# A change to a kernel

A Trainium2 kernel in raw Bass. Each change is traced through the code before it is run; then its result is given, and at the end why.

## The inputs

The reference program's inputs, by name, type and shape:

~~~text
x: float32 [6250, 512]
src: int32 [100000]
dst: int32 [100000]
node_vec1: float32 [6250, 1]
L0_gnn_W1: float32 [512, 8]
L0_gnn_b1: float32 [8]
L0_gnn_gamma: float32 [8]
L0_gnn_beta: float32 [8]
L0_gnn_W2: float32 [8, 512]
L0_gnn_b2: float32 [512]
L0_ffn_w_gate: float32 [1408, 512]
L0_ffn_w_up: float32 [1408, 512]
L0_ffn_w_down: float32 [512, 1408]
L1_gnn_alpha: float32 []
L1_gnn_W: float32 [512, 512]
L1_gnn_b: float32 [512]
L1_ffn_switch_w: float32 [16, 512]
L1_ffn_switch_b: float32 [16]
L1_ffn_expert_w: float32 [16, 512, 512]
L1_ffn_expert_b: float32 [16, 512]
~~~

## The kernel

This version passes the check below. Parts that the changes do not touch are left out, as marked.

~~~python
import concourse.bass as bass
from concourse import mybir
from contextlib import ExitStack
F32 = mybir.dt.float32
F32R = mybir.dt.float32r
BF16 = mybir.dt.bfloat16
F16 = mybir.dt.float16
I32 = mybir.dt.int32
I16 = mybir.dt.int16
U32 = mybir.dt.uint32
ALU = mybir.AluOpType
ACT = mybir.ActivationFunctionType
AX = mybir.AxisListType.X
ds = bass.ds
P = 128
# ... lines 16 to 23 left out
EP = 112
C = EB * EP
U = 20
# ... lines 27 to 29 left out
CU = -(-C // U)
CV = C // V
CX = C + U - 1
BY_U = -(-(1 << 16) // U)
assert all(n * BY_U >> 16 == n // U for n in range(C + 2 * U))
Q = 4
CQ = C // Q
FAR = NT * P
H = 8
H3 = 3 * H
# ... lines 40 to 58 left out
    def step(self, ins):
        ins.then_inc(self.sem, 1)
        if self.i is None:
            self.n += 1
            self.eng.wait_ge(self.sem, self.n)
        else:
            self.k += 1
            self.eng.wait_ge(self.sem, self.i * self.per + (self.start + self.k))
def bc(ap, shape):
    return ap.to_broadcast(list(shape))
def wait_alone(eng, sem, value, fence):
    eng.wait_ge(sem, value)
    eng.sem_inc(fence, 1)
def gather_units(nc, pool, table, srcT, msg, landed, msg_ready):
    def arrived(u):
        pool.wait_ge(landed[u % 2], (u // 2 + 1) * V * 16)
        pool.sem_inc(msg_ready, V // VS)
    for u in range(CV):
        for c in range(u * V, (u + 1) * V):
            nc.gpsimd.indirect_dma_start(msg[:, c, :], None, table,
                                         bass.IndirectOffsetOnAxis(ap=srcT[:, c:c + 1], axis=0)).then_inc(landed[u % 2], 16)
        if u > 0:
            arrived(u - 1)
    arrived(CV - 1)
def tile_range(eng, ranges, t, rows):
    top = {0: (0, C - 1), 1: (1, CU + 1), 2: (1, C // VS + U // VS), 3: (0, NT * (CU + 1))}
    return [eng.value_load(ranges[0:1, j, ds(t, 1)], min_val=top[j][0], max_val=top[j][1]) for j in rows]
def chunk_at(nc, first, b, k, size):
    at = nc.s_assert_within(first + b * U + k, 0, CX - size, skip_runtime_bounds_check_because=
                            "first + units * U <= CX, as block A computes the ranges")
    return ds(at, size)
def build_unit(nc, dve, t, ranges, dstT, tiota, onehot, msg, rest, mstage, split, ready, used, msg_ready):
    c0, units, rows, before = tile_range(dve, ranges, t, (0, 1, 2, 3))
    with dve.Fori(0, units) as b:
        dve.wait_ge(msg_ready, rows + b * (U // VS))
        dve.wait_ge(used, before + b + 1)
        at = chunk_at(nc, c0, b, 0, U)
        hi, mid, lo = (mstage[:, :, j * H:(j + 1) * H] for j in range(3))
        nc.vector.tensor_copy(hi, msg[:, at, :]).then_inc(split, 1)
        dve.wait_ge(split, (before + b) * 3 + 1)
        nc.vector.tensor_tensor(rest[:], msg[:, at, :], hi, ALU.subtract).then_inc(split, 1)
        dve.wait_ge(split, (before + b) * 3 + 2)
# ... lines 101 to 107 stand in the diff
    units, before = tile_range(pe, ranges, t, (1, 3))
    nc.tensor.matmul(acc, identb[:], zerob[:, 0:H3], start=True, stop=False)
    with pe.Fori(0, units) as b:
        pe.wait_ge(ready, before + b + 1)
        for k in range(U):
            last = nc.tensor.matmul(acc, onehot[:, k, :], mstage[:, k, :], start=False, stop=False)
        last.then_inc(used, 1)
    return nc.tensor.matmul(acc, identb[:], zerob[:, 0:H3], start=False, stop=True)
def sum_columns(nc, pe, t, ranges, own, mstage, identb, zerob, acc, onehot, ready, used):
    units, before = tile_range(pe, ranges, t, (1, 3))
    for j in range(COLS):
        nc.tensor.matmul(acc[j * HX:(j + 1) * HX, :], own if j == 0 else zerob[:], identb[:], start=True, stop=False)
    with pe.Fori(0, units) as b:
        pe.wait_ge(ready, before + b + 1)
        for k in range(U):
            j = k % COLS
            last = nc.tensor.matmul(acc[j * HX:j * HX + H3, :], mstage[:, k, :], onehot[:, k, :], start=False, stop=False)
        last.then_inc(used, 1)
    for j in range(COLS):
        last = nc.tensor.matmul(acc[j * HX:(j + 1) * HX, :], zerob[:], identb[:], start=False, stop=True)
    return last
GROUPS = ((0, 1, 2, 3), (4, 5, 6))
def groups(loop, part):
    def run(steps, body, g):
        ks = GROUPS[g]
        for step, j in steps:
            if j is None:
# ... lines 135 to 192 left out
def program(nc, x, src, dst, node_vec, W1, b1, gamma, beta, W2, b2, w_gate, w_up, w_down,
            alpha, Wg, bg, switch_w, switch_b, expert_w, expert_b, out):
    with ExitStack() as whole:
        def sb(ctx, name, shape, dt):
            return ctx.enter_context(nc.sbuf_tensor(name, shape, dt))
        def pb(ctx, name, shape, dt):
            return ctx.enter_context(nc.psum_tensor(name, shape, dt))
# ... lines 200 to 223 left out
        iota = sb(whole, "iota", [P, P], F32)
# ... lines 225 to 239 left out
        with ExitStack() as ctx:
# ... lines 241 to 273 left out
            pT = [pb(ctx, f"pT{i}", [P, D], F32) for i in range(2)]
            pH = pb(ctx, "pH", [P, 512], F32)
            pD = pb(ctx, "pD", [P, 512], F32)
            pL = [pb(ctx, f"pL{i}", [P, 512], F32) for i in range(2)]
# ... lines 278 to 306 left out
            def _(pool):
# ... lines 308 to 314 left out
                nc.gpsimd.iota(iota[:], [[1, P]], base=0, channel_multiplier=0,
                               allow_small_or_imprecise_dtypes=True)
                nc.gpsimd.iota(cid[:, 0, :], [[1, EB]], base=1, channel_multiplier=EB,
                               allow_small_or_imprecise_dtypes=True)
                nc.gpsimd.iota(cid[:, 1, :], [[-1, EB]], base=1000, channel_multiplier=-EB,
# ... lines 320 to 322 left out
            def _(dve):
# ... lines 324 to 336 left out
                tiles = bc(iota[0:EP, 0:NT].unsqueeze(1), full)
                own.step(nc.vector.tensor_tensor(pres[:, 0], bc(mm[:, 0, :].unsqueeze(2), full), tiles, ALU.is_le))
                own.step(nc.vector.tensor_tensor(pres[:, 1], bc(mm[:, 1, :].unsqueeze(2), full), tiles, ALU.is_ge))
                own.step(nc.vector.tensor_tensor(pres[:, 2], pres[:, 0], pres[:, 1], ALU.mult))
                for j in range(2):
                    own.step(nc.vector.tensor_tensor(pres[:, 0], pres[:, 2], bc(cid[:, j, :].unsqueeze(2), full), ALU.mult))
# ... lines 343 to 361 left out
                own.step(nc.vector.tensor_scalar_min(r[2], r[2], float(C - 1)))
                own.step(nc.vector.tensor_sub(r[3], r[0], r[2]))
                own.step(nc.vector.tensor_scalar(r[3], r[3], 1.0, float(U - 1), ALU.max, ALU.add))
                own.step(nc.vector.tensor_scalar_add(r[4], r[2], float(U + VS - 1)))
                own.step(nc.vector.tensor_scalar_mul(r[3], r[3], float(BY_U)))
# ... lines 367 to 382 left out
                def histogram(i, m):
                    n, h = i * HG + m, m % 2
                    dve.wait_ge(s["hist_used"], n + 1)
                    nc.vector.tensor_tensor(
                        ol[:, h, :, :], bc(iota[:].unsqueeze(1), (P, HU, P)),
                        bc(lo_f[:, ds(n * HU, HU)].unsqueeze(2), (P, HU, P)), ALU.is_equal).then_inc(s["ol"], 1)
                    nc.vector.tensor_tensor(
                        oh[:, h, :, :], bc(iota[:, 0:NT].unsqueeze(1), (P, HU, NT)),
                        bc(hiT_f[:, ds(n * HU, HU)].unsqueeze(2), (P, HU, NT)), ALU.is_equal).then_inc(s["oh"], 1)
# ... lines 392 to 421 left out
                own.step(nc.vector.tensor_tensor(hid[:], h1[:], bc(dinv[:].unsqueeze(2), (P, NT, H)), ALU.mult))
# ... lines 423 to 475 left out
                    pe.wait_ge(s["xT"], i * G + (k + 1))
                    for c in range(DK):
                        last = nc.tensor.matmul(pH[:, k * H:(k + 1) * H], xT[:, k % 2, c * P:(c + 1) * P], w1[:, c, :],
                                                start=(c == 0), stop=(c == DK - 1))
                    last.then_inc(s["h_ps"], 1)
                def histogram(i, m):
                    pe.wait_ge(s["ol"], i * HG + (m + 1))
                    pe.wait_ge(s["oh"], i * HG + (m + 1))
                    for c in range(HU):
                        last = nc.tensor.matmul(pD[:, 0:NT], ol[:, m % 2, c, :], oh[:, m % 2, c, :], start=False, stop=False)
                    last.then_inc(s["hist_used"], 1)
                with pe.Fori(0, G) as i:
                    histogram(i, 0)
                    histogram(i, 1)
                    turn(i, 0)
                    for k in range(G):
                        if k + 1 < G:
                            turn(i, k + 1)
                        layer1(i, k)
                        if k % 2 == 0:
                            histogram(i, 2 + k // 2)
                    for m in range(2 + -(-G // 2), HG):
                        histogram(i, m)
                nc.tensor.matmul(pD[:, 0:NT], identb[:], zeros[:], start=False, stop=True).then_inc(s["hist"], 1)
        ffn = whole.enter_context(ExitStack())
        wgu = [sb(ffn, f"wgu_{n}", [P, 2 * FB, DK, P], F32R) for n in ("hi", "lo")]
        msg = sb(ffn, "msg", [P, CX, H], F32)
# ... lines 503 to 509 stand in the diff
            "tail split d_wq d_ps d_hi d_lo d_out".split())}
        w_in = [sem(f"b_w_in{j}") for j in range(2)]
        wd_in = sem("b_wd_in")
        landed = [sem(f"b_landed{h}") for h in range(2)]
        with ExitStack() as ctx:
            wraw = sb(ctx, "wraw", [P, 2, DK, P], F32)
            wq = sb(ctx, "wq", [P, 2, 2, DK, P], F32)
            wdraw = sb(ctx, "wdraw", [P, FB, P], F32)
            wdq = sb(ctx, "wdq", [P, 2, FB, P], F32)
            wdT = sb(ctx, "wdT", [P, 2, FB, P], F32R)
            sc = sb(ctx, "sc", [P, 3, FB], F32)
            vec = sb(ctx, "vec", [P, 3, H], F32)
            agg = sb(ctx, "agg", [P, NT, H], F32)
            sq = sb(ctx, "sq", [P, NT, H], F32)
            mean = sb(ctx, "mean", [P, NT], F32)
            var = sb(ctx, "bvar", [P, NT], F32)
            rstd = sb(ctx, "rstd", [P, NT], F32)
            nw = sb(ctx, "bnw", [P, NT], F32)
            rest = sb(ctx, "rest", [P, 2, NT * H], F32)
            sig = sb(ctx, "bsig", [P, 1], F32)
            zeros = sb(ctx, "zeros", [P, D], F32)
            units = sb(ctx, "units", [1, 3, CQ], I32)
            ext = sb(ctx, "ext", [1, 2, C], F32)
            ur = sb(ctx, "ur", [1, 5, CQ], F32)
            tr = sb(ctx, "tr", [1, 6, NT], F32)
# ... lines 535 to 541 stand in the diff
                sp.wait_ge(s["zero"], 1)
                with sp.Fori(0, (SLOTS + P) // P) as i:
                    sp.dma_start(expert_rows[ds(i * P, P), :], zeros[:]).then_inc(s["zeroed"], 16)
                rest_rows = (SLOTS + P) % P
                sp.dma_start(expert_rows[SLOTS + P - rest_rows:SLOTS + P, :], zeros[0:rest_rows, :]).then_inc(s["zeroed"], 16)
                sp.dma_start(ext[0:1, :, :], extremes.rearrange("(a m) c -> a m c", a=1)).then_inc(s["ext_in"], 16)
                sp.dma_start(tr[0:1, 0, :], lasts).then_inc(s["ext_in"], 16)
                for j, v in enumerate((b1, gamma, beta)):
                    sp.dma_start(vec[:, j, :], v.partition_broadcast(P)).then_inc(s["small_in"], 16)
                with sp.Fori(0, FB) as i:
                    for j, w in enumerate((w_gate, w_up)):
                        wait_alone(sp, s["wq"], i * 2 + (j + 1), s["fence_sp"])
                        sp.dma_start(wraw[:, j, :, :].rearrange("p a b -> p (a b)"), w[ds(i * P, P), :]).then_inc(w_in[j], 16)
                with sp.Fori(0, DK) as i:
                    wait_alone(sp, s["d_wq"], i + 1, s["fence_sp"])
                    sp.dma_start(wdraw[:].rearrange("p a b -> p (a b)"), w_down[ds(i * P, P), :]).then_inc(wd_in, 16)
                    wait_alone(sp, s["d_lo"], (i + 1) * 3 + 1, s["fence_sp"])
                    for j in range(2):
                        sp.dma_start(wd_rows[:, :, j, ds(i * P, P)].rearrange("b f o -> f b o"),
                                     wdT[:, j, :, :].bitcast(F32)).then_inc(s["d_out"], 16)
                    wait_alone(sp, s["d_out"], (i + 1) * 32, s["fence_sp"])
                sp.wait_ge(s["tables"], 1)
                sp.dma_start(units_row, units[:]).then_inc(s["tables_out"], 16)
                sp.wait_ge(s["tables_out"], 16)
                sp.wait_ge(s["zeroed"], ((SLOTS + P) // P + 1) * 16)
                sp.wait_ge(s["hid2"], 1)
                sp.dma_start(hid2_rows.rearrange("(t p) f -> p t f", p=P), hid[:]).then_inc(s["stored"], 16)
                sp.wait_ge(s["stored"], 16)
            @block.gpsimd
            def _(pool):
# ... lines 572 to 574 left out
                pool.sem_inc(s["msg"], U // VS)
            @block.vector
            def _(dve):
# ... lines 578 to 582 left out
                def quantize(w, q, n):
# ... lines 584 to 589 left out
                    own.step(nc.vector.tensor_tensor(q[0], w, bc(over.unsqueeze(2), full), ALU.is_gt))
                    own.step(nc.vector.tensor_tensor(q[1], w, bc(under.unsqueeze(2), full), ALU.is_lt))
                    own.step(nc.vector.tensor_tensor(q[0], q[0], q[1], ALU.subtract))
                    return nc.vector.tensor_tensor(q[0], q[0], bc(scale.unsqueeze(2), full), ALU.mult)
# ... lines 594 to 600 left out
                        dve.wait_ge(s["hi"], i * 2 + (j + 1))
                        at = wgu[1][:, ds(i + j * FB, 1)].rearrange("p a b c -> p (a b) c")
                        hi = wgu[0][:, ds(i + j * FB, 1)].rearrange("p a b c -> p (a b) c").bitcast(F32)
                        nc.vector.tensor_tensor(at, pW[j][:], hi, ALU.subtract).then_inc(s["lo_done"], 1)
                own.end(FB)
                with dve.Fori(0, DK) as i:
                    own.body(i, 7)
                    dve.wait_ge(wd_in, (i + 1) * 16)
                    quantize(wdraw[:], [wdq[:, 0], wdq[:, 1]], FB).then_inc(s["d_wq"], 1)
                    dve.wait_ge(s["d_wq"], i + 2)
                    for m in range(3):
                        g = slice(4 * m, min(4 * m + 4, FB))
                        dve.wait_ge(s["d_hi"], i * 3 + (m + 1))
                        nc.vector.tensor_tensor(wdT[:, 1, g, :], pW[m % 2][:, 0:g.stop - g.start, :],
                                                wdT[:, 0, g, :].bitcast(F32), ALU.subtract).then_inc(s["d_lo"], 1)
                own.end(DK)
                dve.wait_ge(s["ext_in"], 32)
                u = [ur[0:1, j, :] for j in range(5)]
                own.step(nc.vector.memset(ur[:], float(NT - 1)))
                own.step(nc.vector.tensor_reduce(u[0][:, 0:CQ], ext[0:1, 0, :].rearrange("a (u q) -> a u q", q=Q), AX, ALU.min))
                own.step(nc.vector.tensor_reduce(u[1][:, 0:CQ], ext[0:1, 1, :].rearrange("a (u q) -> a u q", q=Q), AX, ALU.max))
                own.step(nc.vector.tensor_scalar_min(ur[0:1, 0:2, :], ur[0:1, 0:2, :], float(NT - 1)))
                own.step(nc.vector.tensor_sub(u[1], u[1], u[0]))
                own.step(nc.vector.tensor_scalar_add(u[1], u[1], 1.0))
                own.step(nc.vector.tensor_copy(units[0:1, 0:2, :], ur[0:1, 0:2, :]))
                own.step(nc.vector.tensor_copy(u[2], u[1]))
                a, b = scan(nc, own, u, 2, 3, CQ, ALU.add)
# ... lines 628 to 639 stand in the diff
                dve.wait_ge(s["agg_used"], NT + 1)
                dve.wait_ge(s["small_in"], 48)
                full = (P, NT, H)
                b1_, gamma_, beta_ = (bc(vec[:, j, :].unsqueeze(1), full) for j in range(3))
                def tt(o, a, b, op):
                    own.step(nc.vector.tensor_tensor(o, a, b, op))
                per_node = lambda v: bc(v[:].unsqueeze(2), full)
                tt(agg[:], agg[:], hid[:], ALU.add)
                tt(agg[:], agg[:], per_node(dinv), ALU.mult)
                tt(agg[:], agg[:], b1_, ALU.add)
                own.step(nc.vector.tensor_reduce(mean[:], agg[:], AX, ALU.add))
                own.step(nc.vector.tensor_scalar_mul(mean[:], mean[:], 1.0 / H))
                tt(agg[:], agg[:], per_node(mean), ALU.subtract)
                tt(sq[:], agg[:], agg[:], ALU.mult)
                own.step(nc.vector.tensor_reduce(var[:], sq[:], AX, ALU.add))
                own.step(nc.vector.tensor_scalar(var[:], var[:], 1.0 / H, EPS, ALU.mult, ALU.add))
                nc.vector.memset(sig[:], 0.0).then_inc(s["var"], 1)
                dve.wait_ge(s["std"], 1)
                newton(nc, own, rstd[:], var[:], nw[:])
                tt(agg[:], agg[:], per_node(rstd), ALU.mult)
                tt(agg[:], agg[:], gamma_, ALU.mult)
                tt(agg[:], agg[:], beta_, ALU.add)
                own.step(nc.vector.tensor_scalar_max(agg[:], agg[:], 0.0))
                tt(hid[:], agg[:], per_node(dinv), ALU.mult)
                dve.sem_inc(s["hid2"], 1)
                own.step(nc.vector.memset(own3[:], 0.0))
                split3(nc, own, own3, hid, rest)
                for j in range(3):
                    own.step(nc.vector.tensor_copy(own3[:, :, H3 + j], degroot[:]))
                    if j < 2:
                        own.step(nc.vector.tensor_tensor(degroot[:], degroot[:], own3[:, :, H3 + j], ALU.subtract))
# ... lines 671 to 685 left out
            def _(pe):
# ... lines 687 to 705 left out
                with pe.Fori(0, NT) as t:
                    pe.wait_ge(s["agg_used"], t + 1)
                    sum_rows(nc, pe, t, ranges, mstage, identb, zerob, acc, onehot,
                             s["onehot"], s["used"]).then_inc(s["agg"], 1)
        next_stage()
        s = {n: sem("c_" + n) for n in (
            "small_in nv_clear msg fence fence_sp fence_pe fence_dve onehot used split agg own_rows aggT conv relu "
            "x1 var std rs xn xT_ps xT_hi xT_lo gate_ps up_ps silu hmul h_hi h_lo down x2 var2 std2 rs2 "
# ... lines 714 to 719 left out
        with ExitStack() as ctx:
            xr = sb(ctx, "xr", [P, G, D], F32)
            xn = sb(ctx, "xn", [P, 2, D], F32)
            xT = [sb(ctx, f"xT{g}", [P, 2, DK, len(ks) * P], F32R) for g, ks in enumerate(GROUPS)]
            hT = sb(ctx, "hT", [P, 2, 2, 4 * P], F32R)
            sil = sb(ctx, "sil", [P, 4 * P], F32)
            wd = sb(ctx, "wd", [P, 2, 2, D], F32R)
            w2b = sb(ctx, "w2b", [P, D], F32)
            own_rows = sb(ctx, "own_rows", [P, 4, HX], BF16)
            small = sb(ctx, "small", [P, NT + 4 + 4 * 16], F32)
            taken = [0]
            def part(name, *shape):
                n = 1
                for size in shape:
                    n *= size
                at = small[:, taken[0]:taken[0] + n]
                taken[0] += n
                names = "abc"[:len(shape)]
                return at.rearrange(f"p ({' '.join(names)}) -> p {' '.join(names)}", **dict(zip(names, shape))) if len(shape) > 1 else at
            nv = part("node_vec", NT)
            pair = sb(ctx, "pair", [P, 2, D], F16)
            spare4 = part("a step between", 4)
            aggT = sb(ctx, "aggT", [P, 4, P], F32)
            st = part("statistics", 4, 6)
            mv = part("mean and variance", 2, 4, 2)
            var = part("variance", 2, 4)
            rs = part("scale and bias", 2, 4, 2)
            acc4 = [pb(ctx, f"acc{j}", [P, D], F32) for j in range(4)]
            pG = pb(ctx, "pG", [P, 4 * P], F32)
            pU = pb(ctx, "pU", [P, 4 * P], F32)
# ... lines 750 to 756 stand in the diff
                if not isinstance(i, int) or i * G + k >= n:
                    eng.wait_ge(s[name], i * G + (k - n + 1))
            def steps_before(i, g, f):
                return i * (2 * FB) + (g * FB + f)
            @block.gpsimd
            def _(pool):
                gather_units(nc, pool, hid2_rows, srcT, msg, landed, s["msg"])
                pool.sem_inc(s["msg"], U // VS)
            @block.sync
            def _(sp):
                def load_x(i, k):
                    last = isinstance(i, int) and i * G + k == NT - 1
                    rows = LAST if last else P
                    sp.dma_start(xr[0:rows, k, :], x[ds((i * G + k) * P, rows), :]).then_inc(x_in[k], 16)
                full = (NT - 1) * P
                sp.wait_ge(s["nv_clear"], 1)
                for j in range(COLS):
                    for m in range(3):
                        at = j * HX + m * H
                        sp.dma_start(w2b[at:at + H, :], W2).then_inc(s["small_in"], 16)
                for m in range(3):
                    sp.dma_start(w2b[H3 + m:H3 + m + 1, :], b2.rearrange("(a n) -> a n", a=1)).then_inc(s["small_in"], 16)
                sp.dma_start(nv[:, 0:NT - 1], node_vec[0:full, :].rearrange("(t p) a -> p (t a)", p=P)).then_inc(s["small_in"], 16)
                sp.dma_start(nv[0:LAST, NT - 1:NT], node_vec[full:N, :]).then_inc(s["small_in"], 16)
                for k in range(G):
                    load_x(0, k)
                def gate(i, g, f):
                    step, slot = steps_before(i, g, f), (g * FB + f) % 2
                    wait_alone(sp, s["down"], step + 1, s["fence_sp"])
                    sp.dma_start(wd[:, slot, :, :].bitcast(F32), wd_rows[f]).then_inc(wd_in[slot], 16)
                def rows(i, k, j):
                    T = i * G + k
                    wait_alone(sp, s["x2"], T + 2, s["fence_sp"])
                    sp.dma_start(x2_rows[ds(T * P, P), :], xr[:, k, :]).then_inc(x2_out[k], 16)
                    wait_alone(sp, s["row_lo"], T + 2, s["fence_sp"])
                    sp.dma_start(xn2_rows[ds(T * P, P), :], pair[:].rearrange("p a b -> p (a b)")).then_inc(row_out, 16)
                    wait_alone(sp, row_out, T * 16 + 16, s["fence_sp"])
                    sp.sem_inc(s["row_stored"], 1)
                    if not isinstance(i, int) or i < G - 1:
                        wait_alone(sp, x2_out[k], (i + 1) * 16, s["fence_sp"])
                        load_x(i + 1, k)
                groups(sp.Fori, Part(gate=gate, rows=rows))
                for k in range(G):
                    sp.wait_ge(x2_out[k], G * 16)
            @block.tensor
            def _(pe):
                for n in ("used", "silu", "hmul", "xT_lo"):
                    pe.sem_inc(s[n], 1)
                pe.sem_inc(s["down"], 2)
                pe.wait_ge(s["small_in"], SMALL_IN)
                def sums(i, k, j):
                    T = i * G + k
                    wait_alone(pe, s["own_rows"], T + 1, s["fence_pe"])
                    if not (isinstance(i, int) and i == 0 and k == 0):
                        wait_alone(pe, s["aggT"], T, s["fence_pe"])
                    sum_columns(nc, pe, T, ranges, own_rows[:, j, :], mstage, identb, zerob, acc, onehot,
                                s["onehot"], s["used"]).then_inc(s["agg"], 1)
                def layer1(i, k, j):
                    T = i * G + k
                    wait_alone(pe, s["relu"] if j else s["xT_lo"], T if j else T + 1, s["fence_pe"])
                    wait_alone(pe, s["aggT"], T + 1, s["fence_pe"])
                    nc.tensor.matmul(pB_flat, aggT[:, j, :], w2b[:], start=True, stop=True).then_inc(s["conv"], 1)
                def turn(i, k, j):
                    T = i * G + k
                    wait_alone(pe, s["xn"], T + 1, s["fence_pe"])
                    wait_alone(pe, s["xT_lo"], T + 1, s["fence_pe"])
                    for c in range(DK):
                        last = nc.tensor.transpose(pB[:, c, :], xn[:, j % 2, c * P:(c + 1) * P], ident[:])
                    last.then_inc(s["xT_ps"], 1)
                def hidden(ps, i, g, f, which):
                    hi, lo = (w[:, which * FB + f] for w in wgu)
                    x_hi, x_lo = xT[g][:, 0], xT[g][:, 1]
                    n = len(GROUPS[g]) * P
                    terms = [(w, v, c) for c in range(DK) for w, v in ((hi, x_hi), (hi, x_lo), (lo, x_hi))]
                    for m, (w, v, c) in enumerate(terms):
                        last = nc.tensor.matmul(ps[:, 0:n], w[:, c, :], v[:, c, :], start=(m == 0), stop=(m == len(terms) - 1))
                    return last
                def gate(i, g, f):
                    if f == 0:
                        wait_alone(pe, s["xT_lo"], i * G + (GROUPS[g][-1] + 2), s["fence_pe"])
                    wait_alone(pe, s["silu"], steps_before(i, g, f) + 1, s["fence_pe"])
                    hidden(pG, i, g, f, 0).then_inc(s["gate_ps"], 1)
                def up(i, g, f):
                    wait_alone(pe, s["hmul"], steps_before(i, g, f) + 1, s["fence_pe"])
                    hidden(pU, i, g, f, 1).then_inc(s["up_ps"], 1)
                def down(i, g, f):
                    step = steps_before(i, g, f)
                    slot = (g * FB + f) % 2
                    if f == 0:
                        wait_alone(pe, s["x2"], i * G + GROUPS[g][0] + 1, s["fence_pe"])
                    wait_alone(pe, wd_in[slot], (i * FB + ((g * FB + f) // 2 + 1)) * 16, s["fence_pe"])
                    wait_alone(pe, s["h_lo"], step + 2, s["fence_pe"])
                    for j in range(len(GROUPS[g])):
                        h_hi, h_lo = (hT[:, slot, m, j * P:(j + 1) * P] for m in range(2))
                        for m, (h, w) in enumerate(((h_hi, 0), (h_hi, 1), (h_lo, 0))):
                            last = nc.tensor.matmul(acc4[j][:], h, wd[:, slot, w, :], start=(f == 0 and m == 0),
                                                    stop=(f == FB - 1 and m == 2))
                    last.then_inc(s["down"], 1)
                groups(pe.Fori, Part(sums=sums, layer1=layer1, turn=turn, gate=gate, up=up, down=down))
            @block.scalar
            def _(act):
                act.sem_inc(s["h_lo"], 1)
                act.sem_inc(s["x2"], 1)
                act.sem_inc(s["row_stored"], 1)
                act.sem_inc(s["row_lo"], 1)
                def sums(i, k, j):
                    T = i * G + k
                    act.wait_ge(s["agg"], T + 1)
                    before_tile(act, "conv", i, k, 3)
                    nc.scalar.copy(aggT[:, j, :], acc).then_inc(s["aggT"], 1)
                def layer1(i, k, j):
                    T = i * G + k
                    act.wait_ge(s["conv"], T + 1)
                    if j >= 2:
                        act.wait_ge(s["x1"], T - 1)
                    elif not (isinstance(i, int) and i == 0 and k < 4):
                        act.wait_ge(s["row_lo"], T - j - (2 if k < 4 else 3))
                    nc.scalar.activation(xn[:, j % 2, :], pB_flat, ACT.Relu, scale=dinv[:, ds(T, 1)]).then_inc(s["relu"], 1)
                def scale(i, g):
                    n = len(GROUPS[g])
                    act.wait_ge(s["var"], i * 2 + (g + 1))
                    nc.scalar.activation(rs[:, 0, 0:n, 0], var[:, 0, 0:n], ACT.Sqrt).then_inc(s["std"], 1)
                def norm(i, k, j):
                    T, g = i * G + k, int(k >= 4)
                    act.wait_ge(s["rs"], i * 2 + (g + 1))
                    if j >= 2:
                        act.wait_ge(s["xT_ps"], T - 1)
                    nc.scalar.activation(xn[:, j % 2, :], xr[:, k, :], ACT.Identity, bias=rs[:, 0, j, 1:2],
                                         scale=rs[:, 0, j, 0:1]).then_inc(s["xn"], 1)
                def turn(i, k, j):
                    T, g = i * G + k, int(k >= 4)
                    act.wait_ge(s["xT_ps"], T + 1)
                    nc.scalar.copy(xT[g][:, 0, :, j * P:(j + 1) * P], pB[:]).then_inc(s["xT_hi"], 1)
                def gate(i, g, f):
                    step, n = steps_before(i, g, f), len(GROUPS[g]) * P
                    act.wait_ge(s["h_lo"], step + 1)
                    act.wait_ge(s["gate_ps"], step + 1)
                    nc.scalar.activation(sil[:, 0:n], pG[:, 0:n], ACT.Silu).then_inc(s["silu"], 1)
                def up(i, g, f):
                    step, n, slot = steps_before(i, g, f), len(GROUPS[g]) * P, (g * FB + f) % 2
                    act.wait_ge(s["hmul"], step + 2)
                    act.wait_ge(s["down"], step + 1)
                    nc.scalar.copy(hT[:, slot, 0, 0:n], sil[:, 0:n]).then_inc(s["h_hi"], 1)
                def scale_rows(i, g):
                    n = len(GROUPS[g])
                    act.wait_ge(s["var2"], i * 2 + (g + 1))
                    nc.scalar.activation(rs[:, 1, 0:n, 0], var[:, 1, 0:n], ACT.Sqrt).then_inc(s["std2"], 1)
                def rows(i, k, j):
                    T, g = i * G + k, int(k >= 4)
                    act.wait_ge(s["rs2"], i * 2 + (g + 1))
                    act.wait_ge(s["row_lo"], T + 1)
                    act.wait_ge(s["row_stored"], T + 1)
                    nc.scalar.activation(xn[:, j % 2, :], xr[:, k, :], ACT.Identity, bias=rs[:, 1, j, 1:2],
                                         scale=rs[:, 1, j, 0:1]).then_inc(s["xn2"], 1)
                    act.wait_ge(s["xn2"], T + 1)
                    nc.scalar.copy(pair[:, 0, :], xn[:, j % 2, :]).then_inc(s["row_hi"], 1)
                groups(act.Fori, Part(sums=sums, layer1=layer1, scale=scale, norm=norm, turn=turn, gate=gate, up=up,
                                      scale_rows=scale_rows, rows=rows))
# ... lines 915 to 921 stand in the diff
                    T = i * G + k
# ... lines 923 to 929 stand in the diff
                        dve.wait_ge(s["small_in"], SMALL_IN)
                    dve.wait_ge(s["relu"], T + 1)
                    dve.wait_ge(x_in[k], (i + 1) * 16)
                    nc.vector.scalar_tensor_tensor(xr[:, k, :], xn[:, j % 2, :], nv[:, ds(T, 1)], xr[:, k, :],
                                                   ALU.mult, ALU.add).then_inc(s["x1"], 1)
                def stats_of(g, m, ready):
                    ks = GROUPS[g]
                    for j, k in enumerate(ks):
                        last = nc.vector.bn_stats(st[:, j, :], xr[:, k, :])
                    own.step(last)
                    dve.sem_inc(s["fence_dve"], 1)
                    for j, k in enumerate(ks):
                        last = nc.vector.bn_aggr(mv[:, m, j, :], st[:, j, :])
                    own.step(last)
                    own.step(nc.vector.tensor_scalar_add(var[:, m, 0:len(ks)], mv[:, m, 0:len(ks), 1], EPS))
                    dve.sem_inc(ready, 1)
                def scales_of(g, m, done):
                    n = len(GROUPS[g])
                    newton(nc, own, rs[:, m, 0:n, 0], var[:, m, 0:n], spare4[:, 0:n])
                    own.step(nc.vector.scalar_tensor_tensor(rs[:, m, 0:n, 1], mv[:, m, 0:n, 0], -1.0, rs[:, m, 0:n, 0],
                                                            ALU.mult, ALU.mult))
                    dve.sem_inc(done, 1)
                def stats(i, g):
                    dve.wait_ge(s["x1"], i * G + (GROUPS[g][-1] + 1))
                    dve.wait_ge(s["xT_lo"], i * G + (GROUPS[g][0] + 1))
                    stats_of(g, 0, s["var"])
                def scale(i, g):
                    dve.wait_ge(s["std"], i * 2 + (g + 1))
                    scales_of(g, 0, s["rs"])
                def turn(i, k, j):
                    T, g = i * G + k, int(k >= 4)
                    dve.wait_ge(s["xT_hi"], T + 1)
                    nc.vector.tensor_tensor(xT[g][:, 1, :, j * P:(j + 1) * P], pB[:],
                                            xT[g][:, 0, :, j * P:(j + 1) * P].bitcast(F32), ALU.subtract).then_inc(s["xT_lo"], 1)
                def up(i, g, f):
                    step, n, slot = steps_before(i, g, f), len(GROUPS[g]) * P, (g * FB + f) % 2
# ... lines 966 to 972 left out
                def residual(i, g):
                    dve.wait_ge(s["down"], steps_before(i, g, FB) + 2)
                    for j, k in enumerate(GROUPS[g]):
                        last = nc.vector.tensor_tensor(xr[:, k, :], xr[:, k, :], acc4[j][:], ALU.add).then_inc(s["x2"], 1)
                    dve.wait_ge(s["x2"], i * G + (GROUPS[g][-1] + 2))
# ... lines 978 to 989 left out
        ffn.close()
        convs.close()
        next_stage()
        s = {n: sem("d_" + n) for n in (
            "tables_in w_in small_in idx fence fence_sp fence_pe fence_dve fence_act rows_ready rows_used oh_ready mm_done added loaded loads "
            "const wT_ps wT scaled aT_ps aT conv x3 var std rs xf xT_ps xT logits lg_done lg expd onehot cum placed "
# ... lines 996 to 1000 left out
        with ExitStack() as ctx:
# ... lines 1002 to 1045 left out
            pV = pb(ctx, "pV", [P, 2, D], F32)
            pT = [pb(ctx, f"pT3{j}", [P, DK, P], F32) for j in range(2)]
            pX = [pb(ctx, f"pX3{j}", [P, DK, P], F32) for j in range(2)]
            pW = [pb(ctx, f"pW3{j}", [P, D], F32) for j in range(2)]
# ... lines 1050 to 1060 left out
            def third(loop, tile, early, late, enter, leave):
# ... lines 1062 to 1064 left out
                def body(i):
                    fixed = isinstance(i, int)
# ... lines 1067 to 1117 left out
            def _(pool):
                own = Steps(pool, s["pool"])
                nc.gpsimd.iota(iotah[:], [[1, P]], base=0, channel_multiplier=0, allow_small_or_imprecise_dtypes=True)
                nc.gpsimd.iota(bases[:], [[P, NT]], base=0, channel_multiplier=0, allow_small_or_imprecise_dtypes=True)
                nc.gpsimd.iota(trash[:], [[0, 1]], base=SLOTS, channel_multiplier=1, allow_small_or_imprecise_dtypes=True)
# ... lines 1123 to 1176 left out
            def _(pe):
# ... lines 1178 to 1191 left out
                for n in ("aT_ps", "conv", "xT_ps", "logits"):
# ... lines 1193 to 1201 left out
                with pe.Fori(0, CQ // 4) as i:
                    for h in range(4):
                        u = i * 4 + h
                        tiles, visits = unit_at(pe, u, (1, 2))
                        pe.reg_mov(free, 1)
                        wait_alone(pe, s["rows_ready"], u + 1, s["fence_pe"])
                        with pe.Fori(0, tiles) as k:
                            wait_alone(pe, s["oh_ready"], visits + k + 1, s["fence_pe"])
                            wait_alone(pe, s["added"], value(pe, free), s["fence_pe"])
                            visit(h)
                            pe.reg_mov(free, visits + k + 3)
                def turn_sums(i, k):
                    T = i * G + k
                    wait_alone(pe, s["scaled"], T + 1, s["fence_pe"])
                    wait_alone(pe, s["aT"], T + before(k), s["fence_pe"])
# ... lines 1217 to 1219 left out
                def convolve(i, k):
                    T = i * G + k
                    wait_alone(pe, s["aT"], T + (1 + FREE), s["fence_pe"])
                    wait_alone(pe, s["x3"], T + before(k), s["fence_pe"])
                    for c in range(DK):
                        last = nc.tensor.matmul(pW[k % 2][:], aT[:, k % 2, c, :], wgT[:, c, :], start=(c == 0), stop=(c == DK - 1))
                    last.then_inc(s["conv"], 1)
                def turn(i, k):
                    T = i * G + k
                    wait_alone(pe, s["xf"], T + 1, s["fence_pe"])
                    wait_alone(pe, s["xT"], T + before(k), s["fence_pe"])
# ... lines 1231 to 1233 left out
                def logits(i, k):
                    T = i * G + k
                    wait_alone(pe, s["xT"], T + (1 + FREE), s["fence_pe"])
                    if k == 0:
                        wait_alone(pe, s["lg"], i + 1, s["fence_pe"])
# ... lines 1239 to 1242 left out
                def cumulate(i, _):
                    wait_alone(pe, s["onehot"], i + 1, s["fence_pe"])
# ... lines 1245 to 1251 left out
            def _(act):
# ... lines 1253 to 1259 left out
                def sums_out(i, k):
                    T = i * G + k
                    act.wait_ge(s["aT_ps"], T + (1 + FREE))
                    act.wait_ge(s["conv"], T + before(k))
# ... lines 1264 to 1294 left out
            def _(dve):
# ... lines 1296 to 1322 left out
                with dve.Fori(0, CQ // 4) as i:
                    for h in range(4):
                        u = i * 4 + h
                        first, tiles, visits = unit_at(dve, u, (0, 1, 2))
                        dve.reg_mov(made, 1)
                        with dve.Fori(0, tiles) as k:
                            tile = within(first + k, NT - 1)
                            wait_alone(dve, s["mm_done"], value(dve, made), s["fence_dve"])
                            nc.vector.scalar_tensor_tensor(
                                oh[:, h % 2], bc(iotah[:].unsqueeze(1), (P, Q, P)), bases[:, ds(tile, 1)],
                                bc(dstF[:, ds(u * Q, Q)].unsqueeze(2), (P, Q, P)), ALU.add, ALU.is_equal).then_inc(s["oh_ready"], 1)
# ... lines 1334 to 1338 left out
                tiles, visits = unit_at(dve, CQ - 1, (1, 2))
                add_pending(visits + tiles - 1)
                wait_alone(dve, s["added"], visits + tiles + 2, s["fence_dve"])
# ... lines 1342 to 1346 left out
                def residual(i, k):
# ... lines 1348 to 1353 left out
                    wait_alone(dve, s["conv"], T + (1 + FREE), s["fence_dve"])
# ... lines 1355 to 1370 left out
                routes_of = bc(iota[:, 0:NX].unsqueeze(1), full)
                def routes(i, _):
                    wait_alone(dve, s["logits"], i * G + (G + FREE), s["fence_dve"])
                    own.step(nc.vector.tensor_tensor(lg[:], pR.rearrange("p (a b) -> p a b", b=NX), bc(swb[:].unsqueeze(1), full), ALU.add))
                    dve.sem_inc(s["lg"], 1)
                    own.step(nc.vector.tensor_reduce(top[:], lg[:], AX, ALU.max))
                    own.step(nc.vector.tensor_tensor(lg[:], lg[:], bc(top[:].unsqueeze(2), full), ALU.subtract))
                    dve.sem_inc(s["lg_done"], 1)
                    own.step(nc.vector.tensor_scalar(other[:], lg[:], 0.0, float(NX), ALU.is_lt, ALU.mult))
                    own.step(nc.vector.tensor_tensor(other[:], other[:], routes_of, ALU.add))
                    own.step(nc.vector.tensor_reduce(rt[:], other[:], AX, ALU.min))
                    own.step(nc.vector.tensor_tensor(oh16[:], routes_of, bc(rt[:].unsqueeze(2), full), ALU.is_equal))
                    own.step(nc.vector.tensor_copy(oh16b[:], oh16[:]))
                    dve.sem_inc(s["onehot"], 1)
                def place(i, _):
# ... lines 1386 to 1395 left out
                    own.step(nc.vector.tensor_scalar(c[1], c[0], float(CAP), None, ALU.is_le))
                    own.step(nc.vector.scalar_tensor_tensor(c[2], rt[:], float(CAP), c[0], ALU.mult, ALU.add))
# ... lines 1398 to 1417 left out
        s = {n: sem("e_" + n) for n in (
            "y_free y_stored wT_ps wT xT_ps xT y y_ps fence_sp fence_pe fence_dve".split())}
# ... lines 1420 to 1423 left out
        with ExitStack() as ctx:
# ... lines 1425 to 1430 left out
            pWT = [pb(ctx, f"pWT{j}", [P, DK, P], F32) for j in range(2)]
            pXT = [pb(ctx, f"pXT{j}", [P, DK, P], F32) for j in range(2)]
            pY = [pb(ctx, f"pY{j}", [P, D], F32) for j in range(2)]
# ... lines 1434 to 1466 left out
            def _(pe):
# ... lines 1468 to 1471 left out
                with pe.Fori(0, NX // 2) as i:
                    for j in range(2):
                        e = i * 2 + j
                        wait_alone(pe, w_in[j], (i + 1) * 16, s["fence_pe"])
                        for c in range(DK):
                            wait_alone(pe, s["wT"], e * DK + (c + 1), s["fence_pe"])
# ... lines 1478 to 1480 left out
                        def product(m):
                            n = sizes[m]
                            wait_alone(pe, s["xT"], e * ET + (m + 3), s["fence_pe"])
                            if m == 0:
                                wait_alone(pe, s["wT"], e * DK + (DK + 2), s["fence_pe"])
                            wait_alone(pe, s["y"], e * ET + (m + 1), s["fence_pe"])
# ... lines 1487 to 1490 left out
                        for m, n in enumerate(sizes):
                            wait_alone(pe, r_in[m], (e + 1) * 16, s["fence_pe"])
                            wait_alone(pe, s["xT"], e * ET + (m + 1), s["fence_pe"])
# ... lines 1494 to 1616 left out
~~~

## The check

Each version is built for the chip and then run in the instruction-level simulator with its race detector on. The run must end, and the outputs must be finite and agree with the reference within bounds. A version can fail by a data race, a semaphore race, a deadlock, NaN or inf, wrong values, a read of memory that it has not written, or a refusal by the build. The simulator fills memory that was never written with NaN and refuses most reads of bytes that still belong to an earlier tile. The race detector takes semaphore waits and drains, with what follows from them, as order. Queue order serves between TensorE's matmuls and transposes, except in the row-tile case below; on another engine it does not order a compute instruction's write after an earlier compute instruction's read, whatever the distance. It also counts as data races, when nothing orders them, two engines on one PSUM bank and 32-partition quadrant, reads included; two matmuls from different row tiles of one tiling mode into one bank and quadrant; and two Pool instructions in which different Q7 cores both read or both write the same 16 partitions, the cores being counted from each operand's start partition. A wait on an engine's compute instruction covers its earlier compute instructions. Most reads of SBUF or PSUM bytes last written under another tensor's name are refused, padding included.

## Change 1, to the kernel above

~~~diff
--- before.py
+++ after.py
@@ -101,7 +101,7 @@
         nc.vector.tensor_copy(mid, rest[:]).then_inc(split, 1)
         dve.wait_ge(split, (before + b) * 3 + 3)
         nc.vector.tensor_tensor(lo, rest[:], mid, ALU.subtract)
-        nc.vector.tensor_tensor(onehot[:], bc(tiota[:].unsqueeze(1), (P, U, P)),
+        nc.vector.tensor_tensor(onehot[:], bc(tiota.unsqueeze(1), (P, U, P)),
                                 bc(dstT[:, at].unsqueeze(2), (P, U, P)), ALU.is_equal).then_inc(ready, 1)
         dve.wait_ge(ready, before + b + 1)
 def sum_rows(nc, pe, t, ranges, mstage, identb, zerob, acc, onehot, ready, used):
@@ -503,7 +503,6 @@
         onehot = sb(ffn, "onehot", [P, U, P], BF16)
         mstage = sb(ffn, "mstage", [P, U, H3], BF16)
         mrest = sb(ffn, "mrest", [P, U, H], F32)
-        tiota = sb(ffn, "tiota", [P, P], F32)
         next_stage()
         s = {n: sem("b_" + n) for n in (
             "tables tables_out zero zeroed ext_in fence fence_sp small_in wq ps hi lo_done dve msg onehot used agg agg_used var std hid2 stored "
@@ -535,7 +534,7 @@
             ti = sb(ctx, "ti", [1, 2, NT], I32)
             pW = [pb(ctx, f"pW{i}", [P, DK, P], F32) for i in range(2)]
             pA = pb(ctx, "pA", [P, 512], F32)
-            acc = pA[:, 0:H3]
+            acc, tiota = pA[:, 0:H3], pA[:, 2 * P:3 * P]
             block = ctx.enter_context(nc.Block())
             @block.sync
             def _(sp):
@@ -628,12 +627,12 @@
                 own.step(nc.vector.tensor_sub(u[b], u[a], u[1]))
                 own.step(nc.vector.tensor_copy(units[0:1, 2, :], u[b]))
                 dve.sem_inc(s["tables"], 1)
-                own.step(nc.vector.tensor_copy(tiota[:], iota[:]))
+                own.step(nc.vector.tensor_copy(tiota, iota[:]))
                 with dve.Fori(0, NT) as t:
                     own.body(t, 1)
                     build_unit(nc, dve, t, ranges, dstT, tiota, onehot, msg, mrest, mstage, s["split"], s["onehot"], s["used"], s["msg"])
                     dve.wait_ge(s["agg"], t + 1)
-                    own.step(nc.vector.tensor_scalar_add(tiota[:], tiota[:], float(P)))
+                    own.step(nc.vector.tensor_scalar_add(tiota, tiota, float(P)))
                     nc.vector.tensor_reduce(agg[:, ds(t, 1), :].rearrange("p a b -> p (a b)"),
                                             acc.rearrange("p (a f) -> p f a", f=H), AX, ALU.add).then_inc(s["agg_used"], 1)
                 own.end(NT)
@@ -750,7 +749,7 @@
             pA = pb(ctx, "pAc", [P, 512], F32)
             pB = pb(ctx, "pB", [P, DK, P], F32)
             pB_flat = pB[:].rearrange("p a b -> p (a b)")
-            acc = pA[:, 0:P]
+            acc, tiota = pA[:, 0:P], pA[:, 2 * P:3 * P]
             block = ctx.enter_context(nc.Block())
             SMALL_IN = (3 * COLS + 3 + 2) * 16
             def before_tile(eng, name, i, k, n):
@@ -915,7 +914,7 @@
             @block.vector
             def _(dve):
                 own = Steps(dve, s["dve"])
-                own.step(nc.vector.tensor_copy(tiota[:], iota[:]))
+                own.step(nc.vector.tensor_copy(tiota, iota[:]))
                 nc.vector.memset(w2b[:], 0.0)
                 nc.vector.memset(nv[:], 0.0).then_inc(s["nv_clear"], 1)
                 def build(i, k, j):
@@ -923,7 +922,7 @@
                     before_tile(dve, "agg", i, k, 3)
                     nc.vector.tensor_copy(own_rows[:, j, :], own3[:, ds(T, 1), :].rearrange("p a b -> p (a b)")).then_inc(s["own_rows"], 1)
                     build_unit(nc, dve, T, ranges, dstT, tiota, onehot, msg, mrest, mstage, s["split"], s["onehot"], s["used"], s["msg"])
-                    own.step(nc.vector.tensor_scalar_add(tiota[:], tiota[:], float(P)))
+                    own.step(nc.vector.tensor_scalar_add(tiota, tiota, float(P)))
                 def layer1(i, k, j):
                     T = i * G + k
                     if isinstance(i, int) and i == 0:
~~~

### Trace

1. The diff, hunk by hunk.
 - build_unit: the first input of the one-hot `tensor_tensor` becomes `bc(tiota.unsqueeze(1), (P, U, P))`, so `tiota` is now an access pattern and not a tensor.
 - Shared allocations: `tiota = sb(ffn, "tiota", [P, P], F32)` goes, freeing 512 bytes per partition of SBUF.
 - Block B allocation: `acc, tiota = pA[:, 0:H3], pA[:, 2 * P:3 * P]`; both are in `pA`, [P, 512] F32.
 - Block B vector: the initial copy and the per-tile `tensor_scalar_add` now write PSUM.
 - Block C allocation: `acc, tiota = pA[:, 0:P], pA[:, 2 * P:3 * P]` in `pAc`.
 - Block C vector: the copy, and the add in `build`, write PSUM.
 No semaphore or wait changes.

2. Space and bounds. `pA` is 512 × 4 = 2048 bytes per partition, exactly one bank. `acc` in block B takes bytes 0 to 95, and `tiota` takes columns 256 to 383, bytes 1024 to 1535. No byte is shared and everything is inside the tensor. In block C `acc` takes bytes 0 to 511. PSUM use does not grow and SBUF use shrinks. Both views nevertheless lie in one bank and on all four quadrants.

3. Operand legality. The one-hot instruction reads `tiota` from PSUM and `dstT` from SBUF, so VectorE has a single PSUM tensor input. The copy and the add write fp32, a 4-byte dtype at a multiple of 4. `iota` is SBUF F32. The instructions are legal for this engine.

4. Who writes the new bytes first? In block B, `own.step(nc.vector.tensor_copy(tiota, iota[:]))` comes before the loop and its step waits on its own semaphore. In block C the same copy is the first vector instruction, into `pAc` under that name. Each block initialises its own view before the first one-hot read, so no unwritten read follows on VectorE's side.

5. Does a matmul with `start=True` damage `tiota`? `nc.tensor.matmul(acc, identb[:], zerob[:, 0:H3], start=True, stop=False)` clears written-bits over the whole bank in its quadrants, but the data outside its output columns stays. No matmul accumulates into columns 256 to 383. The values survive, so this suspicion does not lead to wrong numbers.

6. Now the order between TensorE and VectorE on the bank, block B. TensorE per tile: `pe.wait_ge(s["agg_used"], t + 1)`, then `sum_rows`, whose order is: the opening matmul into `acc`; the loop with `pe.wait_ge(ready, before + b + 1)` and U = 20 matmuls, the last incrementing `used`; the closing matmul, incrementing `agg`. VectorE per tile: `dve.wait_ge(msg_ready, ...)`, `dve.wait_ge(used, before + b + 1)`, the split instructions, the one-hot read of `tiota`, `ready`; after the units, `dve.wait_ge(s["agg"], t + 1)`, the add to `tiota`, and the reduce of `acc` that increments `agg_used`.

7. Units inside one tile. Take a tile with before = 10 and two units. The end count `dve.wait_ge(s["agg_used"], NT + 1)` shows one extra initial increment for `agg_used`; block C prints the same kind of initial increment for `used`. With such an initial 1 in `used`, unit 1 waits for used >= 12, which is reached once the 20 matmuls of unit 0 have completed. TensorE then stands at ready >= 12, which only unit 1's one-hot supplies. Loop matmuls and one-hot reads of the same tile therefore alternate, and the single-buffered `onehot` forces it.

8. Tile end. The closing matmul can run beside nothing of VectorE's on this bank, because `dve.wait_ge(s["agg"], t + 1)` stands before the add and the reduce. The add and reduce are closed on the other side by `agg_used`.

9. Tile start: is the opening matmul ordered with unit 0's one-hot read? Take t = 5, before = 10. The reduce of tile 4 makes agg_used = 6 with the initial 1. TensorE's wait for 6 passes and the opening matmul writes `acc` at once; its `ready` wait comes only afterwards. VectorE enters tile 5 and waits used >= 11, already given by the last unit of tile 4. The split waits concern VectorE's own instructions. `msg_ready` comes from the Pool side. The one-hot then reads `tiota` in the bank. No semaphore is raised by the opening matmul, and none from the one-hot read is awaited before it. The first semaphore raised after that matmul is `used` at the end of unit 0, later than the read. In the other direction, `ready` is awaited only by the loop matmuls. The pair is unordered for every tile t >= 1, with TensorE writing and VectorE reading one bank and all quadrants. The Trainium skill's PSUM page says disjoint columns of one bank still collide, and that guarding is by bank × quadrant, not by address. The check counts this pair as a data race.

10. Does a left-out line close it? Lines 687 to 705 precede TensorE's loop; its body is printed whole, as are `sum_rows`, `build_unit` and the vector loop. Only the first tile, and the initial `tensor_copy` against its opening matmul, could depend on unseen lines. Before the change VectorE's build read `tiota` from SBUF, and its only access to `pA` was the reduce, fenced by `agg` and `agg_used`.

11. Block C. `sum_columns` likewise opens with `start=True` matmuls before its `ready` wait. `wait_alone(pe, s["own_rows"], T + 1, ...)` comes before the one-hot of tile T, and again nothing orders the two. In addition ScalarE's `nc.scalar.copy(aggT[:, j, :], acc)` waits only for `agg` and `conv`, while VectorE's `tensor_scalar_add(tiota, ...)` after `build_unit` waits for neither `agg` nor `aggT` of that tile, so it can also meet the closing matmuls. These are further bank conflicts, met later.

12. Weighing. Nothing in the build forbids the operands, addresses are disjoint and values survive, and no wait was added that could block. The first fault expected is the unordered pair in block B: the opening matmul of `sum_rows` against the one-hot read of `tiota` in `pA`. It is present in the dependence structure on every schedule, so the race detector should report it.

Verdict before the run: it fails with a data race (chance of passing: 3 in 100).

### Result

The version failed with a data race.

~~~text
PsumBankConflict: PSUM bank conflict (core 0): DVE WRITE(pA) and the earlier PE WRITE(pA) both use PSUM bank 2, partitions 0-31, and nothing orders them: the earlier instruction is PE instruction #1327 and engine DVE is only synchronized with PE instructions through #1326.
Prior Instruction I-4167 :  PE Matmult out=[dt.float32@pA_set:[[512, 128], [1, 24]]] in=[dt.bfloat16@zerob_set:[[32, 128], [1, 24]], dt.bfloat16@identb_set:[[128, 128], [1, 128]]] start_tensor_calc=True stop_tensor_calc=False tile_size=(128, 128) tile_position=(0, 0) 
Current Instruction I-3810 : DVE TensorCopy out=[dt.float32@pA_set+256:[[512, 128], [1, 128]]] in=[dt.float32@iota_set:[[128, 128], [1, 128]]]  update:S[b_dve]++1
~~~

## Trying a fix

Steps 9 to 11 found the fault; the message shows its tile-0 case: I-3810, `tensor_copy` into `pA` from column 256, against I-4167, the opening matmul. Each opening needs `ready` first. Block C's printed PSUM tensors likely fill eight banks; the patch leaves `tiota` in `acc`'s bank there, so VectorE also awaits ScalarE's `aggT`.

~~~diff
--- before.py
+++ after.py
@@ -107,4 +107,5 @@
 def sum_rows(nc, pe, t, ranges, mstage, identb, zerob, acc, onehot, ready, used):
     units, before = tile_range(pe, ranges, t, (1, 3))
+    pe.wait_ge(ready, before + 1)
     nc.tensor.matmul(acc, identb[:], zerob[:, 0:H3], start=True, stop=False)
     with pe.Fori(0, units) as b:
@@ -116,4 +117,5 @@
 def sum_columns(nc, pe, t, ranges, own, mstage, identb, zerob, acc, onehot, ready, used):
     units, before = tile_range(pe, ranges, t, (1, 3))
+    pe.wait_ge(ready, before + 1)
     for j in range(COLS):
         nc.tensor.matmul(acc[j * HX:(j + 1) * HX, :], own if j == 0 else zerob[:], identb[:], start=True, stop=False)
@@ -915,5 +917,5 @@
             def _(dve):
                 own = Steps(dve, s["dve"])
-                own.step(nc.vector.tensor_copy(tiota, iota[:]))
+                own.step(nc.vector.tensor_scalar_add(tiota, iota[:], -float(P)))
                 nc.vector.memset(w2b[:], 0.0)
                 nc.vector.memset(nv[:], 0.0).then_inc(s["nv_clear"], 1)
@@ -922,6 +924,7 @@
                     before_tile(dve, "agg", i, k, 3)
                     nc.vector.tensor_copy(own_rows[:, j, :], own3[:, ds(T, 1), :].rearrange("p a b -> p (a b)")).then_inc(s["own_rows"], 1)
+                    before_tile(dve, "aggT", i, k, 1)
+                    own.step(nc.vector.tensor_scalar_add(tiota, tiota, float(P)))
                     build_unit(nc, dve, T, ranges, dstT, tiota, onehot, msg, mrest, mstage, s["split"], s["onehot"], s["used"], s["msg"])
-                    own.step(nc.vector.tensor_scalar_add(tiota, tiota, float(P)))
                 def layer1(i, k, j):
                     T = i * G + k
~~~

Every tile has at least one unit, so unit 0's `ready` puts the opening after the initial write and first one-hot; `used` orders later units. In block C the add moves behind the previous tile's `aggT`, starting from `iota` minus P, with the step count kept. The main risk is a deadlock through the left-out schedule in `groups`; a two-unit tile already required the same `aggT`, which makes that unlikely. Chance of passing: 84 in 100.

The patched version passed the check.

The run confirms that the patched version passes the check; it was not run on a chip. The patch cures the fault and keeps `tiota` in PSUM in both blocks. It gives up the overlap of each opening matmul with its tile's first build, and in block C that of the add and one-hot with the previous tile's `aggT` copy. The eight-bank count rests on the left-out `D` and `DK`. No run tested block C's hunks alone.

## Why change 1 failed

The rule, stated in the check and on the PSUM page, is that two engines on one bank and 32-partition quadrant need an order, whatever the columns. In the passing kernel `tiota` was an SBUF tensor, and in block B's printed loop VectorE met the accumulator's bank only in the reduce, between the `agg` wait and the `agg_used` increment.

On a chip such accesses, if they overlap, raise `PSUM_COLLISION`, and a colliding VectorE write is mostly dropped, by the PSUM page. Whether this pair overlaps in time was not run.

The trace in hindsight. The forecast of a data race was right. Step 9 decided it: the opening matmul waits for `agg_used` alone, while VectorE uses `tiota` in the same bank. Step 12 is false in "The first fault expected is" the pair with "the one-hot read of `tiota`": the reported pair is the initial copy, a write, against tile 0's opening matmul. Step 10 left that pair to unseen lines; the message settles that nothing orders it. Step 7's initial 1 in `used` for block B is inferred from block C. The conflicts of steps 9 and 11 were not reported by the failing run; their reasoning holds in the printed lines. The patched version orders them with the `ready` waits before the openings and, in block C, the `aggT` wait before the add.

To carry over. When an operand moves from SBUF into a free part of a PSUM bank that TensorE writes, check every access to it, the initialising write included, against every matmul that writes the same bank and quadrants, above all an opening `start=True` matmul issued before the loop's first wait, and against every other engine's read or write there.
